# A change to a kernel

A Trainium2 kernel in raw Bass. Each change is traced through the code before it is run; then its result is given, and at the end why.

## The inputs

The reference program's inputs, by name, type and shape:

~~~text
L0_attn_x: float32 [8, 512, 128]
L0_attn_Wq: float32 [128, 1024]
L0_attn_Wk: float32 [128, 1024]
L0_attn_Wv: float32 [128, 1024]
L0_attn_pre_proj: float32 [16, 16]
L0_attn_post_proj: float32 [16, 16]
L0_attn_mem_k: float32 [16, 16, 64]
L0_attn_mem_v: float32 [16, 16, 64]
L0_attn_Wo: float32 [1024, 128]
L0_attn_bo: float32 [128]
L0_ffn_W1: float32 [8, 128, 256]
L0_ffn_b1: float32 [8, 256]
L0_ffn_W3: float32 [8, 128, 256]
L0_ffn_b3: float32 [8, 256]
L0_ffn_W2: float32 [8, 256, 128]
L0_ffn_b2: float32 [8, 128]
L0_ffn_Wg: float32 [128, 8]
L0_ffn_bg: float32 [8]
L0_ffn_Wf: float32 [128, 128]
L0_ffn_bf: float32 [128]
L1_attn_norm_w: float32 [128]
L1_attn_norm_b: float32 [128]
L1_attn_qkv_w: float32 [384, 128]
L1_attn_qkv_b: float32 [384]
L1_attn_proj_w: float32 [128, 128]
L1_attn_proj_b: float32 [128]
L1_ffn_Wr: float32 [128, 8]
L1_ffn_W1: float32 [8, 128, 512]
L1_ffn_b1: float32 [8, 512]
L1_ffn_W2: float32 [8, 512, 128]
L1_ffn_b2: float32 [8, 128]
~~~

## The kernel

This version passes the check below. Parts that the changes do not touch are left out, as marked.

~~~python
import itertools
from contextlib import ExitStack
import numpy as np
import concourse.bass as bass
from concourse import mybir
F32 = mybir.dt.float32
F32R = mybir.dt.float32r
U32 = mybir.dt.uint32
BF16 = mybir.dt.bfloat16
ALU = mybir.AluOpType
ACT = mybir.ActivationFunctionType
AX = mybir.AxisListType
P = 128
B, T, C = 8, 512, 128
NT = T // P
H, DH, NM = 16, 64, 16
HC = H * DH // P
NIT = H // 2
E0, HID0 = 8, 256
E1, HID1 = 8, 512
# ... lines 21 to 31 left out
UNITS = 2 * NT
# ... lines 33 to 43 left out
    def __init__(self, sem, per_row, preset=0):
        self.sem, self.per_row, self.preset = sem, per_row, preset
    def at(self, b, n):
        return b * self.per_row + (n + self.preset)
def build(nc, x, Wq, Wk, Wv, pre, post, mem_k, mem_v, Wo, bo, W1, b1, W3, b3, W2, b2, Wg, bg, Wf, bf,
          norm_w, norm_b, qkv_w, qkv_b, proj_w, proj_b, Wr, V1, c1, V2, c2, out, x0_slots, y0_slots, x_slots, y_slots):
    with ExitStack() as ctx:
# ... lines 51 to 57 left out
        tr = ps("tr", [P, 512])
        sa = ps("sa", [P, 512])
        mb = ps("mb", [P, 512])
# ... lines 61 to 64 left out
        bo_row = sb("bo_row", [1, 1, C])
        ones_row = sb("ones_row", [1, P])
# ... lines 67 to 75 left out
        wr = sb("wr", [P, E1])
# ... lines 77 to 79 left out
        before = sb("before", [P, P], BF16)
        ones_h = sb("ones_h", [P, P], BF16)
# ... lines 82 to 116 left out
        xn = xn_xn1[:, 0, :, :]
        xn1 = xn_xn1[:, 1, :, :]
        xnT = sb("xnT", [P, T])
# ... lines 120 to 128 left out
        wv = sb("wv", [P, NT, 2, C])
# ... lines 130 to 138 left out
        memT = sb("memT", [P, T])
        y0_pick = sb("y0_pick", [P, 2, NT, C])
        sg = sb("sg", [P, NT, C])
        xn1T = sb("xn1T", [P, T])
        lg1 = sb("lg1", [P, NT, E1])
# ... lines 144 to 146 left out
        pos = sb("pos", [P, NT, E1])
# ... lines 148 to 150 left out
        at = sb("at", [P, 4, PICKS])
# ... lines 152 to 157 left out
        def flat(a):
            return a[:, :, :].rearrange("p a n -> p (a n)")
# ... lines 160 to 243 left out
        def sig(name, per_row, preset=0):
            return Signal(sem(name), per_row, preset)
# ... lines 246 to 279 left out
        mem_kept = sig("mem_kept", NIT * UNITS, 4)
        g_ready = [sig("g0_ready", NIT), sig("g1_ready", NIT)]
        key_high = sig("key_high", NIT * 2)
        misc_ready = sig("misc_ready", NIT * 4)
        misc_free = sig("misc_free", NIT * 4)
        sc_ready = sig("sc_ready", NIT * UNITS)
        top_done = sig("top_done", NIT * UNITS)
        nmax_ready = sig("nmax_ready", NIT * UNITS)
        exp_done = sig("exp_done", NIT * UNITS)
        kept_ready = sig("kept_ready", NIT * UNITS, 4)
        rden_ready = sig("rden_ready", NIT * UNITS)
        attn_ready = sig("attn_ready", NIT * UNITS, 4)
        tr_ready = sig("tr_ready", NIT * UNITS, 4)
        attnT_ready = sig("attnT_ready", NIT * UNITS, 1)
        av_done = sig("av_done", NIT * UNITS, 4)
        xn_loaded = sig("xn_loaded", 16)
        xnT_ps = sig("xnT_ps", 1)
        xnT_ready = sig("xnT_ready", 1)
        x_high = sig("x_high", 1)
        x_low = sig("x_low", 1)
        memT_ps = sig("memT_ps", 2)
# ... lines 301 to 306 stand in the diff
        var_ready = sig("var_ready", 1)
        rstd_ready = sig("rstd_ready", 1)
        xn1_ready = sig("xn1_ready", 1)
        xn1_kept = sig("xn1_kept", 16)
        xn1T_ps = sig("xn1T_ps", 1)
        xn1T_ready = sig("xn1T_ready", 1)
        logit_ps = sig("logit_ps", 1)
        logit_ready = sig("logit_ready", 1)
        lg1_read = sig("lg1_read", 1)
# ... lines 316 to 359 left out
        mbs = [mb[:, :], bank(4)]
# ... lines 361 to 366 left out
        def keep_slot(a, u):
            return a[:, KEEP_AT[u % NT]:KEEP_AT[u % NT + 1]]
        def turn_slot(a, u):
            return a[:, TURN_AT[u % NT]:TURN_AT[u % NT + 1]]
# ... lines 371 to 376 stand in the diff
        def misc_done(b, it, name):
            return misc_ready.sem, misc_ready.at(b, entry(name, it))
        def misc_left(b, it, name):
            return misc_free.sem, misc_free.at(b, entry(name, it))
# ... lines 381 to 384 left out
        def _(sp):
# ... lines 386 to 389 left out
            def heads_by_half(a, half):
                return a.rearrange("(c two) k -> two c k", two=2)[half:half + 1].to_broadcast([DH, HC, H])
# ... lines 392 to 406 left out
            for h in range(P // NM):
                sp.dma_start(pre_row[h * NM:(h + 1) * NM], pre.rearrange("(g h) k -> h g k", g=2)[h:h + 1].to_broadcast(
# ... lines 409 to 414 left out
            small = [(wf, Wf), (b2T, b2), (bf_b[:, :], row(bf).partition_broadcast(P)),
                     (bo_row[:, 0, :], row(bo)), (qkv_raw, qkv_w), (projT[:, :], proj_w),
# ... lines 417 to 419 left out
                     (wr[:, :], Wr), (c1c[:, :, :], c1)]
# ... lines 421 to 425 left out
            sp.dma_start(x0_slots.rearrange("(p r) c -> p (r c)", p=P).rearrange("p (k n) -> p k n", n=T),
                         flat(sg).unsqueeze(1).to_broadcast([P, SLOTS0 * C // P // T, T])).then_inc(slots0_cleared, 16)
# ... lines 428 to 433 left out
            for i, b_ in enumerate((b1, b3)):
                sp.dma_start(b13_b[:, :, i * HID0:(i + 1) * HID0],
                             b_.rearrange("(a e) n -> a e n", a=1).to_broadcast([P, E0, HID0])).then_inc(biases_in, 16)
            sp.dma_start(x1_all.rearrange("p b (t c) -> p (b t) c", c=C), x.rearrange("b (t p) c -> p (b t) c", p=P)
                         ).then_inc(x1_in, 16)
            sp.dma_start(x_slots.rearrange("(p r) c -> p (r c)", p=P).rearrange("p (k n) -> p k n", n=T),
                         flat(sg).unsqueeze(1).to_broadcast([P, SLOTS * C // P // T, T])).then_inc(slots_cleared, 16)
# ... lines 441 to 454 left out
            def keep_xn1(b):
                sp.wait_ge(xn1_ready.sem, xn1_ready.at(b - 1, 1))
                sp.dma_start(xn_all[:, bass.ds(b - 1, 1), :].rearrange("p o n -> p (o n)"), flat(xn1)
                             ).then_inc(xn1_kept.sem, 16)
            def next_xn(b):
                sp.wait_ge(xnT_ps.sem, xnT_ps.at(b, 1))
                sp.dma_start(flat(xn), xn_all[:, bass.ds(b + 1, 1), :].rearrange("p o n -> p (o n)")
                             ).then_inc(xn_loaded.sem, 16)
            sp.dma_start(flat(xn), xn_all[:, 0, :]).then_inc(xn_loaded.sem, 16)
# ... lines 464 to 497 left out
        def _(pool):
# ... lines 499 to 526 left out
            pool.memset(ones_row[:, :], 1.0).then_inc(consts, 1)
# ... lines 528 to 558 left out
            for d in range(DUOS0):
# ... lines 560 to 563 left out
                pool.tensor_tensor(hu0[d % 2].rearrange("p (j n) -> p j n", j=2), hb0[d % 2][:, :, 0:HID0],
                                   hb0[d % 2][:, :, HID0:2 * HID0], ALU.mult).then_inc(hu0_ready, 1)
# ... lines 566 to 579 left out
            def next_g(it, k):
                pool.tensor_copy(k_hl[:, :, k, 0:NM], g_hl[:, it % NIT, k, :, :]).then_inc(g_ready[k].sem, 1)
# ... lines 582 to 594 left out
            def picks(b):
                def each(a):
                    return a.unsqueeze(1).to_broadcast([P, 2, NT, E1])
# ... lines 598 to 600 left out
                pool.nop(nofuse=True)
# ... lines 602 to 605 left out
                yield
                pool.tensor_tensor(as_picks(0), pick[:, :, :, :], each(pr1[:, :, :]), ALU.mult)
                pool.tensor_tensor(as_picks(1), pick[:, :, :, :], each(pos[:, :, :]), ALU.mult)
                pool.tensor_tensor(picked[:, 2, :, :], pick[:, :, :, :].rearrange("p k t e -> p (k t) e"),
                                   e_base[:, :].unsqueeze(1).to_broadcast([P, PICKS, E1]), ALU.mult)
                yield
# ... lines 612 to 616 left out
                yield
                pool.drain()
                pool.tensor_scalar(at[:, 0, :], of_pick[:, 1, :], float(CAP - 1), b_base[:, 0:1], ALU.min, ALU.add)
                pool.tensor_scalar(at[:, 1, :], of_pick[:, 1, :], float(CAP) - 0.5, THROWN, ALU.is_ge, ALU.mult)
# ... lines 621 to 623 left out
                pool.nop(nofuse=True)
                pool.tensor_tensor(p_pick[:, bass.ds(b - 1, 1), :].rearrange("p o n -> p (o n)"), of_pick[:, 0, :], at[:, 2, :], ALU.mult)
                yield
# ... lines 627 to 632 left out
                yield
            def scatter(n):
                pool.indirect_dma_start(
                    out=x_slots, out_offset=bass.IndirectOffsetOnAxis(ap=put_at[:, n:n + 1], axis=0),
                    in_=xn1[:, n % NT, :], in_offset=None, bounds_check=SLOTS - 1, oob_is_err=False
# ... lines 638 to 641 left out
            def normalise(b, n, u):
                t = u % NT
                src, dst = keep_slot(kept, u), turn_slot(attn, u)
                it, head = divmod(u, UNITS)
                pool.wait_ge(rden_ready.sem, rden_ready.at(b, n))
                pool.wait_ge(tr_ready.sem, tr_ready.at(b, n - 4))
                pool.nop(nofuse=True)
                pool.tensor_scalar(dst, src[:, NM:NM + P * (t + 1)], rden[:, t:t + 1], 1.0, ALU.mult, ALU.mult
                                   ).then_inc(attn_ready.sem, 1)
                if u == 0:
                    pool.wait_ge(memT_ps.sem, memT_ps.at(b, 0))
                    pool.nop(nofuse=True)
                pool.tensor_scalar(attn_mem[:, t, 2 * (it % NIT) + head // NT, :], src[:, 0:NM],
                                   rden[:, t:t + 1], 1.0, ALU.mult, ALU.mult).then_inc(mem_kept.sem, 1)
            def row(b, tail, last=False):
                def norm(it, u):
                    v = it * UNITS + u
                    normalise(b, v + 1, v)
                def gather0(n):
                    pool.indirect_dma_start(
                        out=y0_pick[:, n // NT, n % NT, :], out_offset=None, in_=y0_slots,
                        in_offset=bass.IndirectOffsetOnAxis(ap=put0[:, n:n + 1], axis=0)).then_inc(y0_taken.sem, 16)
                routing = picks(b) if tail else None
                for it in range(NIT):
                    for u in range(UNITS):
                        if it or u or tail:
                            norm(it, u - 1)
                        if not tail and it + 1 < NIT and u in (2, 5):
                            split_m(it + 1, int(u == 5))
                        if last and 1 <= it <= 4 and u == 5:
# ... lines 672 to 674 left out
                        if u == 0:
                            pool.wait_ge(sc_ready.sem, sc_ready.at(b, it * UNITS))
                            pool.nop(nofuse=True)
                            next_g(it, 1)
                        if u == 4:
                            pool.wait_ge(sc_ready.sem, sc_ready.at(b, it * UNITS + 4))
                            pool.nop(nofuse=True)
# ... lines 682 to 688 stand in the diff
                        if 1 <= it <= 4 and u in (3, 6):
                            gather0(2 * (it - 1) + (u == 6))
                        if tail and it == 1 and u == 2:
                            root(b)
                        if tail and (it, u) in ((5, 5), (5, 6), (5, 7), (6, 0), (6, 1)):
                            next(routing)
                        if tail and (it, u) in SCATTER_AT:
# ... lines 696 to 699 left out
            row(B - 1, True, last=True)
# ... lines 701 to 724 left out
        def _(act):
            def copied(dst, src, stage, scale=1.0):
                act.wait_ge(su_pe, stage)
                act.activation(dst, src, ACT.Copy, scale=scale).then_inc(su_act, 1)
            def folds(first, dst):
                with act.Fori(0, 2) as i:
                    for j in range(2):
                        act.wait_ge(chunk_read.sem, (2 * HC) * i + ((first + j + 2) * HC))
                        act.activation(dst[:, bass.ds(4 * i + 2 * j, 2), :, :].rearrange("p a k c -> p (a k c)"),
                                       bank(j), ACT.Copy).then_inc(fold_copied.sem, 1)
            for r in range(B):
# ... lines 736 to 738 left out
                act.activation(xn0T[r % 2], (tr, sa)[r % 2][:, :], ACT.Copy).then_inc(xn0T_ready, 1)
# ... lines 740 to 745 left out
            for half in range(2):
                for j in range(4):
                    rows, at = slice(half * DH, (half + 1) * DH), (2 * j + half) * NM
                    ins = act.activation(mem_k_diag[rows, :, j, at:at + NM], mem_kT[rows, :, j, :], ACT.Copy)
# ... lines 750 to 756 left out
            for q, src in enumerate((mb[:, :], bank(4), bank(0), bank(1))):
                copied(w2f[:, 2 * q:2 * q + 2, :, :].rearrange("p e m c -> p (e m c)"), src, 4 + q, scale=0.5)
            for q, src in enumerate((bank(3), sa[:, :])):
                copied(b2f_b[:, 4 * q:4 * q + 4, :].rearrange("p e c -> p (e c)"), src, 8 + q)
            def high0(q):
# ... lines 762 to 764 left out
                act.activation(x0T_hl[q % 2][0], tr[:, :], ACT.Copy).then_inc(x0T_high, 1)
# ... lines 766 to 770 left out
            def turned0(d):
# ... lines 772 to 774 left out
                act.activation(hh0T[d % 2], sa[:, :], ACT.Copy).then_inc(hh0T_ready, 1)
            def y0_out(q):
# ... lines 777 to 779 left out
                act.activation(y0_sb[q % 2], mbs[q % 2], ACT.Copy).then_inc(y0_copied, 1)
# ... lines 781 to 788 left out
                if d >= 4 and d % 2 == 0:
                    y0_out(d // 2 - 2)
            def evacuate(b, it, name, dst):
                act.wait_ge(*misc_done(b, it, name))
# ... lines 793 to 799 stand in the diff
                act.activation(x_hl[:, 0, :], xnT[:, :], ACT.Copy).then_inc(x_high.sem, 1)
            def keys(b, it, k):
                evacuate(b, it, f"keys{k}", k_hl[:, 0, k, NM:KEYS]).then_inc(key_high.sem, 1)
            def exps(b, n, u):
                t = u % NT
                src, w = score_slot(u)
                act.wait_ge(nmax_ready.sem, nmax_ready.at(b, n))
                act.activation(keep_slot(ex, u), src, ACT.Exp, bias=nmax[:, t:t + 1]).then_inc(exp_done.sem, 1)
            def turned(b, n, u):
                t = u % NT
                act.wait_ge(tr_ready.sem, tr_ready.at(b, n))
                act.wait_ge(av_done.sem, av_done.at(b, n - 4))
# ... lines 812 to 835 stand in the diff
                    turned(b, -2, -3)
                keys(b, 0, 0)
                if tail:
                    turned(b, -1, -2)
# ... lines 840 to 868 stand in the diff
            with act.Fori(1, B - 1) as b:
                row(b, True)
            row(B - 1, True, last=True)
            for u in (-3, -2, -1):
                turned(B, u + 1, u)
            for _ in row_tail(B):
                pass
            def high(e):
# ... lines 877 to 879 left out
                act.activation(xT_hl[e % 2][0][:, 0:T], tr[:, :], ACT.Copy)
                act.activation(xT_hl[e % 2][0][:, T:ROWS_E], sa[:, 0:P], ACT.Copy).then_inc(xT_ready.sem, 1)
# ... lines 882 to 893 left out
            def hnorm(r):
                act.wait_ge(hn_ready.sem, r + 1)
                act.wait_ge(hT_ps.sem, r + 1)
                act.activation(hnT[r % 2], bank(0), ACT.Copy).then_inc(hT_ready.sem, 1)
            hnorm(0)
            for r in range(B + 1):
                if r < B:
# ... lines 901 to 903 left out
                    act.activation(cw[:, r % 2, :], tr[:, 0:C], ACT.Exp, bias=cmax[:, r % 2:r % 2 + 1], scale=float(1.0 / np.sqrt(T))
# ... lines 905 to 910 left out
                if r < B:
                    act.wait_ge(cwT_ps.sem, r + 1)
                    act.activation(cwT[:, r % 2, :], sa[:, 0:C], ACT.Copy).then_inc(cwT_ready.sem, 1)
                    act.wait_ge(aT_ps.sem, r + 1)
                    act.activation(aT[r % 2], bank(2), ACT.Copy).then_inc(aT_ready.sem, 1)
        @block.vector
        def _(dve):
# ... lines 918 to 931 left out
            for t in range(BLOCKS):
# ... lines 933 to 935 left out
                ins = dve.tensor_scalar(xb, xb, mv[:, t, 0:1], rstd[:, t:t + 1], ALU.subtract, ALU.mult)
                if t % NT == NT - 1:
                    ins.then_inc(xn0_ready, 1)
            def top2(pr, lg, rank, red_, a, b_, ties, n, exps):
# ... lines 940 to 942 left out
                dve.tensor_tensor(lg, lg, red_.unsqueeze(2).to_broadcast([P, n, E0]), ALU.subtract).then_inc(exps[0], 1)
                dve.wait_ge(exps[1], exps[2])
# ... lines 945 to 948 left out
                dve.tensor_tensor(pr, pr, red_.unsqueeze(2).to_broadcast([P, n, E0]), ALU.mult)
                dve.drain()
                other = pr.unsqueeze(2).to_broadcast([P, n, E0, E0])
                own = pr.unsqueeze(3).to_broadcast([P, n, E0, E0])
# ... lines 953 to 1022 left out
            def scale_chunks(first, src, col):
                with dve.Fori(0, 2) as i:
                    for j in range(2):
                        for c in range(HC):
                            dve.wait_ge(chunk_read.sem, (2 * HC) * i + ((first + j) * HC + c + 1))
                            dve.nop(nofuse=True)
                            dve.tensor_tensor(scaled[:, c, :, :], src[:, c, :].unsqueeze(1).to_broadcast([P, 4, C]),
                                              col[:, c, bass.ds(8 * i + 4 * j, 4)].unsqueeze(2).to_broadcast([P, 4, C]),
                                              ALU.mult).then_inc(chunk_ready, 1)
# ... lines 1032 to 1035 left out
            for g in range(2):
                ins = dve.scalar_tensor_tensor(out=pre_mix[:, g, :, :], in0=pre_row[:, g, :].unsqueeze(2).to_broadcast([P, H, NM]),
                                               scalar=float(DH) ** -0.5,
                                               in1=same_slot.unsqueeze(1).to_broadcast([P, H, NM]), op0=ALU.mult, op1=ALU.mult)
# ... lines 1040 to 1045 left out
            dve.tensor_scalar(qkvT[:, :, :].rearrange("p a c -> p (a c)"), qkv_raw, norm_w_col, None, ALU.mult)
            dve.drain()
            for s in (mem_kept, kept_ready, attn_ready, tr_ready, attnT_ready, av_done):
# ... lines 1049 to 1051 left out
            def low0(q):
                dve.wait_ge(x0T_high, q + 1)
                dve.tensor_tensor(x0T_hl[q % 2][1], tr[:, :], x0T_hl[q % 2][0], ALU.subtract).then_inc(x0T_low, 1)
# ... lines 1055 to 1063 left out
            def silu0(d):
                dve.wait_ge(th0_ready, d + 1)
                dve.scalar_tensor_tensor(out=hh0[d % 2], in0=hh0[d % 2], scalar=1.0, in1=hu0[d % 2],
                                         op0=ALU.add, op1=ALU.mult).then_inc(hh0_ready, 1)
# ... lines 1068 to 1077 left out
            def x_lows(b):
                dve.wait_ge(x_high.sem, x_high.at(b, 1))
                dve.tensor_tensor(x_hl[:, 1, :], xnT[:, :], x_hl[:, 0, :], ALU.subtract).then_inc(x_low.sem, 1)
            def keys_low(b, it, k):
                dve.wait_ge(key_high.sem, key_high.at(b, 2 * it + k + 1))
                dve.nop(nofuse=True)
                dve.tensor_tensor(k_hl[:, 1, k, NM:KEYS], mb[:, :], k_hl[:, 0, k, NM:KEYS], ALU.subtract
                                  ).then_inc(misc_free.sem, 1)
            def top(b, n, u):
# ... lines 1087 to 1089 left out
                dve.nop(nofuse=True)
                dve.max(top8[:, t, :], src).then_inc(top_done.sem, 1)
                dve.wait_ge(top_done.sem, top_done.at(b, n))
                dve.tensor_scalar(nmax[:, t:t + 1], top8[:, t, 0:1], -1.0, None, ALU.mult
                                  ).then_inc(nmax_ready.sem, 1)
            def keep(b, n, u):
                t = u % NT
                src, w = score_slot(u)
                dve.wait_ge(exp_done.sem, exp_done.at(b, n))
                dve.wait_ge(mem_kept.sem, mem_kept.at(b, n - 4))
                dve.scalar_tensor_tensor(out=keep_slot(kept, u), in0=src, scalar=top8[:, t, 7:8],
                                         in1=keep_slot(ex, u), op0=ALU.is_ge, op1=ALU.mult,
                                         accum_out=den[:, t:t + 1]).then_inc(kept_ready.sem, 1)
                dve.wait_ge(kept_ready.sem, kept_ready.at(b, n))
                dve.reciprocal(rden[:, t:t + 1], den[:, t:t + 1]).then_inc(rden_ready.sem, 1)
            def row_tail(b):
                r = b - 1
                dve.wait_ge(y0_taken.sem, y0_taken.at(r, 16 * PICKS))
                for t in range(NT):
                    dve.scalar_tensor_tensor(out=facc[:, t, :], in0=y0_pick[:, 0, t, :], scalar=p0_pick[:, bass.ds(r, 1), t],
                                             in1=bf_b[:, :], op0=ALU.mult, op1=ALU.add)
                yield
                dve.drain()
                for t in range(NT):
                    ins = dve.scalar_tensor_tensor(out=facc[:, t, :], in0=y0_pick[:, 1, t, :],
                                                   scalar=p0_pick[:, bass.ds(r, 1), NT + t],
                                                   in1=facc[:, t, :], op0=ALU.mult, op1=ALU.add)
                ins.then_inc(z0_ready.sem, 1)
                yield
                dve.wait_ge(gate_tanh.sem, gate_tanh.at(r, 1))
# ... lines 1120 to 1129 stand in the diff
                dve.tensor_tensor(x1, flat(sg), x1, ALU.add)
                yield
                dve.drain()
                for t in range(NT):
                    dve.bn_stats(stats[:, t, :], x1_all[:, bass.ds(r, 1), t * C:(t + 1) * C].rearrange("p o n -> p (o n)"))
                yield
# ... lines 1136 to 1139 left out
                dve.tensor_scalar(veps[:, 0:NT], mv[:, 0:NT, 1], EPS, None, ALU.add).then_inc(var_ready.sem, 1)
                yield
                dve.wait_ge(rstd_ready.sem, rstd_ready.at(r, 1))
                for t in range(NT):
                    ins = dve.tensor_scalar(xn1[:, t, :], x1_all[:, bass.ds(r, 1), t * C:(t + 1) * C].rearrange("p o n -> p (o n)"),
# ... lines 1145 to 1154 stand in the diff
                                  ALU.subtract).then_inc(logit_ready.sem, 1)
                yield
                dve.wait_ge(gexp_done.sem, gexp_done.at(r, 1))
                dve.tensor_reduce(red[:, 0:NT], pr1[:, :, :], AX.X, ALU.add)
                dve.drain()
                dve.reciprocal(red[:, 0:NT], red[:, 0:NT])
                yield
                dve.drain()
                dve.tensor_tensor(pr1[:, :, :], pr1[:, :, :], red[:, 0:NT].unsqueeze(2).to_broadcast([P, NT, E1]), ALU.mult)
                yield
                dve.drain()
                other = pr1[:, :, :].unsqueeze(2).to_broadcast([P, NT, E1, E1])
                own = pr1[:, :, :].unsqueeze(3).to_broadcast([P, NT, E1, E1])
                dve.tensor_tensor(cmpa[:, :, :, :], other, own, ALU.is_gt)
                dve.tensor_tensor(cmpb[:, :, :, :], other, own, ALU.is_equal)
                yield
                dve.drain()
                dve.tensor_tensor(cmpb[:, :, :, :], cmpb[:, :, :, :],
                                  ties1[:, :, :].unsqueeze(1).to_broadcast([P, NT, E1, E1]), ALU.mult)
                yield
                dve.drain()
                dve.tensor_tensor(cmpa[:, :, :, :], cmpa[:, :, :, :], cmpb[:, :, :, :], ALU.add)
                yield
# ... lines 1178 to 1181 left out
                yield
                dve.wait_ge(scattered.sem, scattered.at(r, 16 * PICKS))
                dve.wait_ge(xn1_kept.sem, xn1_kept.at(r, 16))
                yield
            DVE_TAIL = {(0, 0): 1, (0, 1): 1, (0, 2): 1, (0, 3): 1, (0, 5): 1, (0, 7): 1, (1, 0): 1, (1, 3): 1,
                        (3, 3): 1, (3, 7): 1, (4, 0): 1, (4, 1): 1, (4, 2): 1, (4, 4): 1, (4, 6): 1, (7, 7): 1}
            def row(b, tail, last=False):
                rest = row_tail(b) if tail else None
                if tail:
                    keep(b, 0, -1)
                keys_low(b, 0, 0)
                for it in range(NIT):
                    for u in range(UNITS):
                        v = it * UNITS + u
# ... lines 1196 to 1207 stand in the diff
            dve.wait_ge(x1_in, 16)
            x_lows(0)
            row(0, False)
            with dve.Fori(1, B - 1) as b:
                row(b, True)
            row(B - 1, True, last=True)
            keep(B, 0, -1)
# ... lines 1215 to 1224 left out
            def low(e):
                dve.wait_ge(xT_ready.sem, e + 1)
                dve.tensor_tensor(xT_hl[e % 2][1][:, 0:T], tr[:, :], xT_hl[e % 2][0][:, 0:T], ALU.subtract)
                dve.tensor_tensor(xT_hl[e % 2][1][:, T:ROWS_E], sa[:, 0:P], xT_hl[e % 2][0][:, T:ROWS_E], ALU.subtract
# ... lines 1229 to 1235 left out
            def y_of(e):
# ... lines 1237 to 1240 left out
                dve.tensor_tensor(y_sb[e % 2][:, 0:NT, :], mbs[0].rearrange("p (s c) -> p s c", c=C),
                                  c2_e.to_broadcast([P, NT, C]), ALU.add)
                dve.tensor_tensor(y_sb[e % 2][:, NT:NS, :], mbs[1][:, 0:C].rearrange("p (s c) -> p s c", c=C),
                                  c2_e.to_broadcast([P, NS - NT, C]), ALU.add).then_inc(y_ready.sem, 1)
# ... lines 1245 to 1256 left out
            def hnorm(r):
# ... lines 1258 to 1260 left out
                for t in range(NT):
                    ins = dve.tensor_scalar(hn[r % 2][:, t, :], xn_all[:, r, t * C:(t + 1) * C], mv1[:, r, t, 0:1],
                                            rstd1[:, r, t:t + 1], ALU.subtract, ALU.mult)
# ... lines 1264 to 1266 left out
            for r in range(B + 1):
                last = r - 1
                if r < B:
                    dve.wait_ge(qk_ps.sem, r + 1)
                    for j in range(2):
                        ins = dve.tensor_tensor(
                            qk[r % 2][:, 2 * j:2 * j + 2, :, :].rearrange("p t a c -> p t (a c)"),
                            mbs[j].rearrange("p (t n) -> p t n", t=2),
                            qk_bias[:, :, :].rearrange("p a c -> p (a c)").unsqueeze(1).to_broadcast([P, 2, 2 * C]), ALU.add)
                    ins.then_inc(qk_ready.sem, 1)
                if r:
                    dve.wait_ge(proj_ps.sem, r)
                    dve.tensor_tensor(s1[last % 2], bank(3), s1[last % 2], ALU.add).then_inc(s1_ready.sem, 1)
                if r < B:
                    dve.wait_ge(cw_ps.sem, r + 1)
                    dve.tensor_reduce(cmax[:, r % 2:r % 2 + 1], tr[:, 0:C], AX.X, ALU.max)
                    dve.drain()
                    dve.tensor_scalar(cmax[:, r % 2:r % 2 + 1], cmax[:, r % 2:r % 2 + 1], float(-1.0 / np.sqrt(T)), None, ALU.mult
                                      ).then_inc(cmax_ready.sem, 1)
                    dve.tensor_tensor(s1[r % 2].rearrange("p (t c) -> p t c", t=NT), xn_all[:, r, :].rearrange("p (t c) -> p t c", t=NT),
                                      pb_b[:, :].unsqueeze(1).to_broadcast([P, NT, C]), ALU.add)
                if r + 1 < B:
                    hnorm(r + 1)
                if r:
                    got = y_pick[last % 3]
                    dve.wait_ge(taken[last % 3].sem, 16 * PICKS * (last // 3 + 1))
                    for t in range(NT):
                        dve.tensor_scalar(z[:, t * C:(t + 1) * C], got[:, 0, t, :], p_pick[:, last, t:t + 1], None, ALU.mult)
# ... lines 1295 to 1307 left out
                if r:
                    dve.wait_ge(z_tanh.sem, r)
                    dve.scalar_tensor_tensor(out=zg, in0=zg, scalar=1.0, in1=z, op0=ALU.add, op1=ALU.mult)
                    if last >= 2:
                        dve.wait_ge(stored[last % 2], 16 * (last // 2))
# ... lines 1313 to 1315 left out
                    dve.tensor_tensor(y_out[last % 2], zg, x1_all[:, last, :], ALU.add).then_inc(out_ready.sem, 1)
        @block.tensor
        def _(pe):
# ... lines 1319 to 1327 left out
            def turn(dst, src):
                for t in range(NT):
                    ins = pe.transpose(dst[:, t * P:(t + 1) * P], src[:, t * C:(t + 1) * C], ident[:, :])
                return ins
            pe.wait_ge(consts, 1)
            pe.wait_ge(loaded_v, 16 * N_V)
            for r in range(B + 1):
                if r < B:
# ... lines 1336 to 1338 left out
                    turn((tr, sa)[r % 2], xn_all[:, r, :]).then_inc(xn0T_ps, 1)
# ... lines 1340 to 1350 left out
            for t in range(BLOCKS):
                n = BLOCKS - t
                ins = pe.matmul(bank(2)[:, (t + 1) * E0:(BLOCKS + 1) * E0], ones_h[:, :],
                                chosen0[:, t:t + 1, :].to_broadcast([P, n, E0]), start=False, stop=(t == BLOCKS - 1),
                                skip_group_check=True)
# ... lines 1356 to 1379 left out
            for q, dst in enumerate((mb[:, :], bank(4), bank(0), bank(1))):
# ... lines 1381 to 1385 left out
            for q, dst in enumerate((bank(3), sa[:, :])):
                for j in range(4):
                    ins = pe.matmul(dst[:, j * C:(j + 1) * C], b2T[:, 4 * q + j:4 * q + j + 1].to_broadcast([P, P]), wf,
# ... lines 1389 to 1391 left out
            pe.matmul(bank(2)[:, 0:2 * C], norm_b_col.to_broadcast([P, P]), qkv_raw[:, 0:2 * C], start=True, stop=True)
# ... lines 1393 to 1396 left out
            def turned0(q):
# ... lines 1398 to 1400 left out
                turn(tr, xg0[q % 2].rearrange("p s c -> p (s c)")).then_inc(xg0_turned, 1)
# ... lines 1402 to 1416 left out
            def hh_turned0(d):
# ... lines 1418 to 1420 left out
                turn(sa, hh0[d % 2]).then_inc(hh0T_ps, 1)
# ... lines 1422 to 1445 left out
            def scores(b, n, u):
                t = u % NT
                it, k = u // UNITS, u % UNITS // NT
                dst, w = score_slot(u)
                if u % NT == 0:
                    pe.wait_ge(g_ready[k].sem, g_ready[k].at(b, it + 1))
                    pe.wait_ge(*misc_left(b, it, f"keys{k}"))
                pe.wait_ge(kept_ready.sem, kept_ready.at(b, n - 4))
                cut = w if w <= 512 else w - 256
                for lo, hi in ((0, cut), (cut, w)):
                    if lo == hi:
                        continue
                    for i, (a, m) in enumerate(PARTS):
                        pe.matmul(dst[:, lo:hi], x_hl[:, a, t * P:(t + 1) * P], k_hl[:, m, k, lo:hi],
# ... lines 1460 to 1469 stand in the diff
                ins.then_inc(tr_ready.sem, 1)
# ... lines 1471 to 1476 stand in the diff
                    ins = pe.matmul(sa[:, t * C:(t + 1) * C], src[:, j * P:(j + 1) * P], wv[:, j, k, :],
                                    start=False, stop=False, skip_group_check=True)
                ins.then_inc(av_done.sem, 1)
            def misc(b, it, name, guard, pieces):
                pe.wait_ge(*guard)
                for at, width, lhsT, rhs, start, stop in pieces:
                    ins = pe.matmul(mb[:, at:at + width], lhsT, rhs, start=start, stop=stop)
                ins.then_inc(misc_ready.sem, 1)
                return misc_left(b, it, name)
            def keys(b, it, k, guard, first):
                if first:
                    pe.wait_ge(mt_split, 2 * it + k + 1)
                return misc(b, it, f"keys{k}", guard, [(0, T, mt_hl[:, it, k, w, :], x_hl[:, m, :], i == 0, i == 2)
                                                       for i, (w, m) in enumerate(PARTS)])
            def values(b, it, k, guard):
                return misc(b, it, f"values{k}", guard, [(t * C, C, xnT[:, t * P:(t + 1) * P], n_all[:, it, k, :], True, True)
                                                         for t in range(NT)])
            def x_turned(b, guard):
                if guard is not None:
# ... lines 1496 to 1507 stand in the diff
            def mem_attend(b, g):
                pe.wait_ge(memT_ready.sem, memT_ready.at(b, g + 1))
                for t in range(NT):
                    ins = pe.matmul(sa[:, t * C:(t + 1) * C], memT[:, t * P:(t + 1) * P], r_all[:, g, :],
                                    start=False, stop=(g == 1), skip_group_check=True)
                return ins
            def xn1_turned(b, guard):
# ... lines 1515 to 1527 stand in the diff
                pe.wait_ge(*guard)
# ... lines 1529 to 1540 stand in the diff
                pe.wait_ge(x_low.sem, x_low.at(b, 1))
                guard = keys(b, 0, 0, guard, not tail)
                if tail:
                    turned(b, -1, -2)
                    attend(b, -2, -3)
# ... lines 1546 to 1567 stand in the diff
                                    turned(b, 0, -1)
                                    attend(b, -1, -2)
# ... lines 1570 to 1594 stand in the diff
            row(0, False)
            with pe.Fori(1, B - 1) as b:
                row(b, True)
            row(B - 1, True, last=True)
            for u in (-3, -2, -1):
# ... lines 1600 to 1606 stand in the diff
                pe.wait_ge(xg_loaded[e % 2], 16 * (e // 2 + 1))
                if e:
                    pe.wait_ge(xT_low.sem, e)
                for s in range(NS):
                    dst = tr[:, s * P:(s + 1) * P] if s < NT else sa[:, 0:P]
# ... lines 1612 to 1640 left out
            pe.wait_ge(*guard)
# ... lines 1642 to 1656 left out
            def hn_turned(r):
# ... lines 1658 to 1660 left out
                turn(bank(0), flat(hn[r % 2])).then_inc(hT_ps.sem, 1)
# ... lines 1662 to 1664 left out
            for r in range(B + 1):
# ... lines 1666 to 1683 left out
                if r < B:
# ... lines 1685 to 1687 left out
                    for t in range(NT):
                        ins = pe.matmul(tr[:, 0:C], qk[r % 2][:, t, 0, :], qk[r % 2][:, t, 1, :], start=(t == 0), stop=(t == NT - 1))
# ... lines 1690 to 1695 left out
                    pe.transpose(sa[:, 0:C], cw[:, r % 2, :], ident[:, :]).then_inc(cwT_ps.sem, 1)
# ... lines 1697 to 1732 left out
        args.append(nc.dram_tensor(name, (n, C), F32, kind="Internal").ap())
# ... lines 1734 to 1736 left out
~~~

## The check

Each version is built for the chip and then run in the instruction-level simulator with its race detector on. The run must end, and the outputs must be finite and agree with the reference within bounds. A version can fail by a data race, a semaphore race, a deadlock, NaN or inf, wrong values, a read of memory that it has not written, or a refusal by the build. The simulator fills memory that was never written with NaN and refuses most reads of bytes that still belong to an earlier tile.

## Change 1, to the kernel above

~~~diff
--- before.py
+++ after.py
@@ -301,6 +301,7 @@
         memT_ready = sig("memT_ready", 2)
         s0_ready = sig("s0_ready", 1)
         sa_read = sig("sa_read", 1)
+        s0_used = sig("s0_used", 1)
         y0_taken = sig("y0_taken", 16 * PICKS)
         z0_ready = sig("z0_ready", 1)
         gate_tanh = sig("gate_tanh", 1)
@@ -371,6 +372,8 @@
         def entry(name, it):
             if name == "keys0":
                 return 4 * it + 1 if it == 0 else 4 * it
+            if name == "values1" and it < 0:
+                return 0
             if name == "values1":
                 return 4 * it + 5 if it < NIT - 1 else 4 * it + 4
             return 4 * it + {"keys1": 2, "values0": 3}[name]
@@ -682,7 +685,7 @@
                             next_g(it + 1, 0)
                         if it == 0 and u == 7:
                             if tail:
-                                pool.wait_ge(z0_ready.sem, z0_ready.at(b - 1, 1))
+                                pool.wait_ge(s0_used.sem, s0_used.at(b - 1, 1))
                             pool.nop(nofuse=True)
                             pool.tensor_copy(put0[:, :], take0[:, bass.ds(b, 1), :].rearrange("p o n -> p (o n)"))
                             pool.drain()
@@ -793,7 +796,7 @@
                 return act.activation(dst, mb[:, :], ACT.Copy)
             def x_turned(b):
                 act.wait_ge(xnT_ps.sem, xnT_ps.at(b, 1))
-                act.activation(xnT[:, :], mb[:, :], ACT.Copy).then_inc(xnT_ready.sem, 1)
+                act.activation(xnT[:, :], tr[:, :], ACT.Copy).then_inc(xnT_ready.sem, 1)
             def x_highs(b):
                 act.wait_ge(xnT_ready.sem, xnT_ready.at(b, 1))
                 act.wait_ge(sc_ready.sem, sc_ready.at(b, 0))
@@ -812,24 +815,31 @@
                 act.activation(turn_slot(attnT, u), tr[:, 0:P * (t + 1)], ACT.Copy).then_inc(attnT_ready.sem, 1)
             def mem_turned(b, g):
                 act.wait_ge(memT_ps.sem, memT_ps.at(b, g + 1))
-                act.activation(memT[:, :], mb[:, :], ACT.Copy).then_inc(memT_ready.sem, 1)
+                act.activation(memT[:, :], tr[:, :], ACT.Copy).then_inc(memT_ready.sem, 1)
             def row_tail(b):
                 act.wait_ge(z0_ready.sem, z0_ready.at(b - 1, 1))
                 act.activation(sg[:, :, :], facc[:, :, :], ACT.Tanh, scale=0.5).then_inc(gate_tanh.sem, 1)
                 yield
                 mem_turned(b - 1, 1)
                 yield
+                act.wait_ge(s0_ready.sem, s0_ready.at(b - 1, 1))
+                act.activation(y0_pick[:, 0, :, :].rearrange("p t c -> p (t c)"), sa[:, :], ACT.Copy).then_inc(sa_read.sem, 1)
+                yield
                 act.wait_ge(xn1T_ps.sem, xn1T_ps.at(b - 1, 1))
-                act.activation(xn1T[:, :], mb[:, :], ACT.Copy).then_inc(xn1T_ready.sem, 1)
+                act.activation(xn1T[:, :], tr[:, :], ACT.Copy).then_inc(xn1T_ready.sem, 1)
+                yield
+                act.wait_ge(logit_ps.sem, logit_ps.at(b - 1, 1))
+                act.activation(lg1[:, :, :], tr[:, 0:NT * E1].rearrange("p (t e) -> p t e", t=NT), ACT.Copy
+                               ).then_inc(lg1_read.sem, 1)
                 yield
                 act.wait_ge(logit_ready.sem, logit_ready.at(b - 1, 1))
                 act.activation(pr1[:, :, :], lg1[:, :, :], ACT.Exp).then_inc(gexp_done.sem, 1)
                 yield
                 act.wait_ge(pos_ps.sem, pos_ps.at(b - 1, 1))
-                act.activation(pos[:, :, :].rearrange("p t e -> p (t e)"), mb[:, 0:NT * E1], ACT.Copy
+                act.activation(pos[:, :, :].rearrange("p t e -> p (t e)"), tr[:, 0:NT * E1], ACT.Copy
                                ).then_inc(pos_ready.sem, 1)
                 yield
-            ACT_TAIL = {(0, 1): 1, (0, 2): 1, (2, 2): 1, (3, 6): 1, (5, 2): 1}
+            ACT_TAIL = {(0, 0): 1, (0, 1): 1, (0, 2): 1, (2, 2): 1, (3, 2): 1, (3, 6): 1, (5, 2): 1}
             def row(b, tail, last=False):
                 rest = row_tail(b) if tail else None
                 if tail:
@@ -840,29 +850,29 @@
                 for it in range(NIT):
                     for u in range(UNITS):
                         v = it * UNITS + u
-                        if it == NIT - 1 and u == 7 and not last:
-                            x_highs(b + 1)
-                        exps(b, v + 1, v)
                         if it == 0 and u < 3:
                             if u == 0 and tail:
                                 turned(b, 0, -1)
                         else:
                             turned(b, v - 2, v - 3)
+                        if it == NIT - 1 and u == 7 and not last:
+                            x_highs(b + 1)
+                        exps(b, v + 1, v)
                         if u == 0:
                             keys(b, it, 1)
-                        if u == 1 or u == 6:
-                            k = int(u == 6)
+                        if u == 4 and it + 1 < NIT:
+                            keys(b, it + 1, 0)
+                        if u == 3 or (u == 7 and it + 1 < NIT) or (u == 4 and it == NIT - 1):
+                            k = int(u != 3)
                             act.wait_ge(av_done.sem, av_done.at(b, it * UNITS + (k - 1) * NT))
                             evacuate(b, it, f"values{k}", wv[:, :, k, :]).then_inc(misc_free.sem, 1)
-                            if it == NIT - 1 and u == 6 and not last:
-                                x_turned(b + 1)
-                        if u == 4 and it + 1 < NIT:
-                            keys(b, it + 1, 0)
-                        if it == 4 and u == 3:
-                            mem_turned(b, 0)
+                        if it == NIT - 1 and u == 5 and not last:
+                            x_turned(b + 1)
                         if tail:
                             for _ in range(ACT_TAIL.get((it, u), 0)):
                                 next(rest)
+                        if it == 4 and u == 2:
+                            mem_turned(b, 0)
             x_turned(0)
             x_highs(0)
             row(0, False)
@@ -1120,10 +1130,9 @@
                 dve.scalar_tensor_tensor(out=sg[:, :, :], in0=sg[:, :, :], scalar=1.0, in1=facc[:, :, :], op0=ALU.add, op1=ALU.mult)
                 yield
                 dve.drain()
-                dve.wait_ge(s0_ready.sem, s0_ready.at(r, 1))
-                dve.scalar_tensor_tensor(out=sg[:, :, :], in0=sg[:, :, :], scalar=0.5,
-                                         in1=sa[:, :].rearrange("p (t c) -> p t c", t=NT),
-                                         op0=ALU.mult, op1=ALU.mult).then_inc(sa_read.sem, 1)
+                dve.wait_ge(sa_read.sem, sa_read.at(r, 1))
+                dve.scalar_tensor_tensor(out=sg[:, :, :], in0=sg[:, :, :], scalar=0.5, in1=y0_pick[:, 0, :, :],
+                                         op0=ALU.mult, op1=ALU.mult).then_inc(s0_used.sem, 1)
                 yield
                 x1 = x1_all[:, bass.ds(r, 1), :].rearrange("p o n -> p (o n)")
                 dve.drain()
@@ -1145,10 +1154,7 @@
                                             mv[:, t, 0:1], rstd[:, t:t + 1], ALU.subtract, ALU.mult)
                 ins.then_inc(xn1_ready.sem, 1)
                 yield
-                dve.wait_ge(logit_ps.sem, logit_ps.at(r, 1))
-                dve.tensor_copy(lg1[:, :, :], mb[:, 0:NT * E1].rearrange("p (t e) -> p t e", t=NT)
-                                ).then_inc(lg1_read.sem, 1)
-                dve.drain()
+                dve.wait_ge(lg1_read.sem, lg1_read.at(r, 1))
                 dve.tensor_reduce(red[:, 0:NT], lg1[:, :, :], AX.X, ALU.max)
                 dve.drain()
                 dve.tensor_tensor(lg1[:, :, :], lg1[:, :, :], red[:, 0:NT].unsqueeze(2).to_broadcast([P, NT, E1]),
@@ -1196,12 +1202,12 @@
                         top(b, v + 1, v)
                         if it == NIT - 1 and u == 7 and not last:
                             x_lows(b + 1)
-                        if v:
-                            keep(b, v, v - 1)
                         if u == 1:
                             keys_low(b, it, 1)
                         if u == 5 and it + 1 < NIT:
                             keys_low(b, it + 1, 0)
+                        if v:
+                            keep(b, v, v - 1)
                         if tail:
                             for _ in range(DVE_TAIL.get((it, u), 0)):
                                 next(rest)
@@ -1460,10 +1466,10 @@
                                   start=(i == 0), stop=(i == 2 and hi < w), skip_group_check=True)
                 pe.matmul(dst[:, w - P:w], ident_h[:, :], causal[:, :], start=False, stop=True,
                           skip_group_check=True).then_inc(sc_ready.sem, 1)
-            def turned(b, n, u):
+            def turned(b, n, u, tr_left=None):
                 t = u % NT
                 pe.wait_ge(attn_ready.sem, attn_ready.at(b, n))
-                pe.wait_ge(attnT_ready.sem, attnT_ready.at(b, n - 1))
+                pe.wait_ge(*(tr_left or (attnT_ready.sem, attnT_ready.at(b, n - 1))))
                 src = turn_slot(attn, u)
                 for j in range(t + 1):
                     ins = pe.transpose(tr[:, j * P:(j + 1) * P], src[:, j * P:(j + 1) * P], ident[:, :])
@@ -1471,6 +1477,8 @@
             def attend(b, n, u):
                 t = u % NT
                 k = u % UNITS // NT
+                if t == 0:
+                    pe.wait_ge(*misc_left(b, u // UNITS, f"values{k}"))
                 pe.wait_ge(attnT_ready.sem, attnT_ready.at(b, n))
                 src = turn_slot(attnT, u)
                 for j in range(t + 1):
@@ -1496,12 +1504,13 @@
                     pe.wait_ge(*guard)
                 pe.wait_ge(xn_loaded.sem, xn_loaded.at(b, 16))
                 pe.nop(nofuse=True)
-                turn(mb, flat(xn)).then_inc(xnT_ps.sem, 1)
+                turn(tr, flat(xn)).then_inc(xnT_ps.sem, 1)
+                return xnT_ready.sem, xnT_ready.at(b, 1)
             def mem_turned(b, g, guard):
                 pe.wait_ge(*guard)
                 pe.wait_ge(mem_kept.sem, mem_kept.at(b, NIT * UNITS * (g + 1) // 2))
                 for t in range(NT):
-                    ins = pe.transpose(mb[:, t * P:(t + 1) * P],
+                    ins = pe.transpose(tr[:, t * P:(t + 1) * P],
                                        attn_mem[:, t, 8 * g:8 * g + 8, :].rearrange("p h m -> p (h m)"), ident[:, :])
                 ins.then_inc(memT_ps.sem, 1)
                 return memT_ready.sem, memT_ready.at(b, g + 1)
@@ -1515,13 +1524,13 @@
                 pe.wait_ge(*guard)
                 pe.wait_ge(xn1_ready.sem, xn1_ready.at(b - 1, 1))
                 pe.nop(nofuse=True)
-                turn(mb, flat(xn1)).then_inc(xn1T_ps.sem, 1)
+                turn(tr, flat(xn1)).then_inc(xn1T_ps.sem, 1)
                 return xn1T_ready.sem, xn1T_ready.at(b - 1, 1)
             def logits(b, guard):
                 pe.wait_ge(*guard)
                 pe.wait_ge(xn1T_ready.sem, xn1T_ready.at(b - 1, 1))
                 for t in range(NT):
-                    ins = pe.matmul(mb[:, t * E1:(t + 1) * E1], xn1T[:, t * P:(t + 1) * P], wr[:, :], start=True, stop=True)
+                    ins = pe.matmul(tr[:, t * E1:(t + 1) * E1], xn1T[:, t * P:(t + 1) * P], wr[:, :], start=True, stop=True)
                 ins.then_inc(logit_ps.sem, 1)
                 return lg1_read.sem, lg1_read.at(b - 1, 1)
             def positions(b, guard):
@@ -1529,12 +1538,13 @@
                 pe.wait_ge(chosen_ready.sem, chosen_ready.at(b - 1, 1))
                 for t in range(NT):
                     for s in range(t + 1):
-                        ins = pe.matmul(mb[:, t * E1:(t + 1) * E1], before[:, :] if s == t else ones_h[:, :],
+                        ins = pe.matmul(tr[:, t * E1:(t + 1) * E1], before[:, :] if s == t else ones_h[:, :],
                                         chosen[:, s, :], start=(s == 0), stop=(s == t))
                 ins.then_inc(pos_ps.sem, 1)
                 return pos_ready.sem, pos_ready.at(b - 1, 1)
             def row(b, tail, last=False):
-                guard = (xnT_ready.sem, xnT_ready.at(b, 1))
+                guard = (misc_free.sem, misc_free.at(b, 0)) if tail else (xnT_ready.sem, xnT_ready.at(b, 1))
+                tr_left = None
                 if tail:
                     turned(b, -2, -3)
                     attend(b, -3, -4)
@@ -1546,22 +1556,11 @@
                 for it in range(NIT):
                     for u in range(UNITS):
                         v = it * UNITS + u
-                        if u == 6:
+                        scores(b, v + 1, v)
+                        if u == 3:
+                            guard = values(b, it, 0, guard)
+                        if u == 7 and it + 1 < NIT:
                             guard = values(b, it, 1, guard)
-                        if it == NIT - 1 and u == 7 and not last:
-                            x_turned(b + 1, guard)
-                        if tail and (it, u) == (2, 2):
-                            guard = xn1_turned(b, guard)
-                        if tail and (it, u) == (3, 2):
-                            guard = logits(b, guard)
-                        if tail and (it, u) == (5, 2):
-                            guard = positions(b, guard)
-                        if u == 3:
-                            if it == 0 and tail:
-                                mem_attend(b - 1, 1).then_inc(s0_ready.sem, 1)
-                            if it == 4:
-                                guard = mem_turned(b, 0, guard)
-                        scores(b, v + 1, v)
                         if it == 0 and u < 3:
                             if tail:
                                 if u == 0:
@@ -1570,25 +1569,37 @@
                                 if u == 1:
                                     attend(b, 0, -1)
                                 if u == 2:
-                                    guard = mem_turned(b - 1, 1, guard)
+                                    mem_attend(b - 1, 1).then_inc(s0_ready.sem, 1)
                         else:
-                            turned(b, v - 2, v - 3)
+                            turned(b, v - 2, v - 3, tr_left)
+                            tr_left = None
+                            if v == 4:
+                                if tail:
+                                    pe.wait_ge(sa_read.sem, sa_read.at(b - 1, 1))
+                                    pe.nop(nofuse=True)
+                                pe.matmul(sa[:, :], ones_row[:, :], bo_row[:, :, :].to_broadcast([1, NT, C]),
+                                          start=True, stop=False, skip_group_check=True)
                             if v >= 4:
                                 attend(b, v - 3, v - 4)
-                        if it == 0 and u == 3:
-                            if tail:
-                                pe.wait_ge(sa_read.sem, sa_read.at(b - 1, 1))
-                                pe.nop(nofuse=True)
-                            pe.matmul(sa[:, :], ones_row[:, :], bo_row[:, :, :].to_broadcast([1, NT, C]),
-                                      start=True, stop=False, skip_group_check=True)
                         if u == 0:
                             guard = keys(b, it, 1, guard, not tail)
-                        if u == 1:
-                            guard = values(b, it, 0, guard)
-                        if u == 4 and it + 1 < NIT:
-                            guard = keys(b, it + 1, 0, guard, not tail)
+                        if u == 4:
+                            guard = keys(b, it + 1, 0, guard, not tail) if it + 1 < NIT else values(b, it, 1, guard)
                         if it == 4 and u == 7:
                             mem_attend(b, 0)
+                        turned_by = (attnT_ready.sem, attnT_ready.at(b, v - 2))
+                        if tail and v == 1:
+                            tr_left = mem_turned(b - 1, 1, (attnT_ready.sem, attnT_ready.at(b, 0)))
+                        if it == 4 and u == 2:
+                            tr_left = mem_turned(b, 0, turned_by)
+                        if tail and (it, u) == (2, 2):
+                            tr_left = xn1_turned(b, turned_by)
+                        if tail and (it, u) == (3, 2):
+                            tr_left = logits(b, turned_by)
+                        if tail and (it, u) == (5, 2):
+                            tr_left = positions(b, turned_by)
+                        if it == NIT - 1 and u == 5 and not last:
+                            tr_left = x_turned(b + 1, turned_by)
             pe.wait_ge(y0_copied, GROUPS0)
             pe.wait_ge(hh0T_ready, DUOS0)
             x_turned(0, None)
@@ -1600,7 +1611,7 @@
                 turned(B, u + 1, u)
                 attend(B, u, u - 1)
             attend(B, 0, -1)
-            guard = mem_turned(B - 1, 1, misc_left(B - 1, NIT - 1, "values1"))
+            guard = mem_turned(B - 1, 1, (attnT_ready.sem, attnT_ready.at(B, 0)))
             mem_attend(B - 1, 1).then_inc(s0_ready.sem, 1)
             guard = positions(B, logits(B, xn1_turned(B, guard)))
             def turned_in(e):
~~~

### Trace

1. Hunks in order.
- New signal `s0_used`, 1 per row.
- `entry("values1", it<0)` gives 0.
- Pool's wait at (0,7) moves from `z0_ready` to `s0_used`.
- ACT `x_turned`, `mem_turned`, xn1T and pos copies read `tr` instead of `mb`. New ACT copies: `sa` to `y0_pick[:,0]` (`sa_read`), and logits from `tr` to `lg1` (`lg1_read`). `ACT_TAIL` goes to 7 entries.
- ACT row: `turned` before `exps`; values at u=3 and u=7 (u=4 in it=7); `x_turned` at (7,5); `mem_turned(b,0)` at (4,2).
- DVE: takes s0 from `y0_pick[:,0]`, waits `lg1_read`, and `keys_low` precedes `keep`.
- PE: `turned` takes `tr_left`; `attend` waits for values when t==0; the side work goes to `tr`; row order and row guard change; the epilogue guard changes.

2. Is the `mb` numbering still the issue order? Per it the PE now issues keys1 (u=0), values0 (u=3), keys0 of it+1 (u=4), values1 (u=7). Entries for it=0: 1, 2, 3, 4, 5; for it=1: 6, 7, 8, 9; for it=7: keys0 28 and values1(6) 29, then 30, 31, 32 with values1 at u=4. Total 32 = `NIT * 4`. Every piece after the first waits on its predecessor's `misc_left`, so increments from DVE and ACT come one at a time and no count is met early. A row with tail starts on `misc_free.at(b, 0)` = 32b, the previous row's values1.

3. The new wait in `attend`. Unit 0 at v=4: `misc_left(b,0,"values0")` = 3, evacuated by ACT at u=3. Unit 4 at v=8: count 5, evacuated at u=7. Unit 56 at v=60: 31. Unit 60 is `attend(b+1,-3,-4)`: t=0, k=1, `u // UNITS` = -1, entry 0, count 32(b+1). All were issued on the PE earlier. The reverse direction: ACT waits `av_done` at 8it-4 for k=0, whose last old reader is unit 8it-5 with exactly that n; for k=1 it waits 8it, reached on the PE at v=8it+3, before u=7. For it=7, u=4 needs 56, reached at v=59. `wv` is covered both ways.

4. `tr` is now shared. Could a side write land before ACT has copied a transposed block, or the reverse? At (2,2), v=18: `turned(b,16,15)`, `attend`, then `xn1_turned` guarded by `attnT_ready.at(b, 16)`, which is ACT's copy of that block. The next `turned(b,17,16,tr_left)` waits `xn1T_ready`. (3,2) returns `lg1_read`, (5,2) `pos_ready`, (4,2) `memT_ready`, (7,5) `xnT_ready.at(b+1,1)` consumed at v=62. At v=1 the guard is `attnT_ready.at(b,0)`, and no `turned` runs at v=2, so v=3 consumes `tr_left`. ACT alone reads `tr` in these rows. The small start=True groups in `tr` run one after another, and `first_mm` clears bits, not data (the PSUM page of the Trainium skill), so finished columns survive.

5. ACT order against PE. At v=18 ACT runs `turned(16)`, `exps`, then the tail's xn1T: same order as the PE. At v=34, `mem_turned` follows `turned(32)`. At v=61, `turned(59)` then `x_turned`. The seven tail yields map to (0,0), (0,1), (0,2), (2,2), (3,2), (3,6), (5,2): tanh, memT, s0, xn1T, lg1, exp, pos.

6. Does tanh at (0,0) hang on DVE's z0 at (0,1)? Before that tail ACT has done `turned(0)`, `exps(1)` and `keys(b,0,1)`. DVE at v=1 needs `sc_ready` 2, `key_high` 2 and `exp_done` 1. The PE reaches scores 2 after keys1, whose guard is keys0's DVE release. No link needs ACT past that tail, so z0 arrives.

7. The rest of the row head. PE v=1: `mem_turned(b-1,1)` needs `mem_kept` of n=0, from Pool at v=0. Pool's unit 0 waits `memT_ps` 2b, supplied by that same PE step. PE v=2: `mem_attend` waits ACT's memT at (0,1). ACT (0,2) copies `sa`; DVE (0,3) uses it; the PE at v=4 waits `sa_read` before `start=True` on `sa`. No PE instruction at v=3 writes `sa`: `attend` starts at v>=4. Closed.

8. `y0_pick[:,0]` gets a new writer. Its old reader is DVE's first facc pass at (0,0); ACT has waited on `z0_ready`, raised after a drain by a later DVE instruction. Its next writer is `gather0` at it>=1, behind Pool's `s0_used` wait at (0,7), and `s0_used` sits on the DVE instruction that reads it. `s0_used.at(b-1,1)` = b, and r=b-1 has raised it to b. DVE (0,3) depends on ACT (0,2), both well before (0,7). The DVE now has two SBUF inputs, both full-partition tiles starting at partition 0, and the copy out of `sa` is fp32 of 512 columns: legal.

9. DVE with `keys_low` before `keep`: a cycle? At u=1 DVE waits for ACT `keys(it,1)` at v=8it, which follows `turned(8it-2)` and `exps(8it+1)`. Those need keep n=8it-2 and top n=8it+1, both already issued. At u=5, ACT's keys0 at v=8it+4 needs `turned` n=8it+2 and values0. Both are behind earlier DVE work. No cycle.

10. End of row, v=63. PE: scores 64 (`kept_ready` 60), then `turned(61)`. ACT: `turned(61)`, `x_highs` (`sc_ready` 64), then `exps(64)`. DVE: top 64, `x_lows`, then keep 63. attn n=61 comes from Pool at v=61. Nothing waits for keep 63 before `x_lows`. `xnT` is overwritten by ACT at (7,5), after its own evacuation of values1 at (7,4), the last PE reader; `x_hl` is rewritten only after score 64.

11. `lg1`: ACT writes it at (3,2); DVE waits `lg1_read` at (3,3), then logits are subtracted and `logit_ready` releases ACT's Exp at (3,6). The previous row's DVE readers finished before that row's `logit_ready`, which ACT waited on. The dropped drain ordered only the DVE copy, now gone.

12. Edges. `x_turned(0, None)` now writes `tr` after `y0_copied` and `hh0T_ready`; the last setup readers of `tr` feed the x0T products behind those outputs, though the PE waits in lines 1402 to 1445 are left out. The epilogue runs `mem_turned` after `attnT_ready.at(B,0)`, then xn1, logits and positions, each on the previous evacuation. `turned_in(0)` itself waits on `xg_loaded` alone, but it stands behind the printed `pe.wait_ge(*guard)`. Is ACT's pos copy still reading? Routing of the last row takes `pos` into the scatter offsets, and the expert input comes from those slots, so a load of complete slots follows `pos_ready`. The SP lines are left out, but the printed `pe.wait_ge(*guard)`, on the `pos_ready` that `positions` returns, gives the order.

13. Weighing: no fault was found. The riskiest access is the shared `tr` bank between `turned` and the side transposes; `pe.wait_ge(*(tr_left or (attnT_ready.sem, attnT_ready.at(b, n - 1))))` with `turned_by` closes it. The unseen edges in step 12 are the remaining doubt. The expectation is that the check is passed.

Verdict before the run: it passes the check (chance of passing: 86 in 100).

### Result

The version passed the check. It also gave the right result on a Trainium2 chip.

## Why change 1 passed

A near version failed with a data race:

~~~text
RaceCondition: Single-core race (core 0)
READ(wv) without proper synchronization with prior op WRITE(wv) which is Activation instruction #153, but this READ is only synchronized with Activation instructions through #151.
Prior Instruction I-4259 : ACT Activation wait:S[misc_ready]>=3 out=[dt.float32@wv_set:[[1024, 128], [256, 4], [1, 128]]] in=[dt.float32@mb_set:[[512, 128], [1, 512]], 0, 1, 0] func=ActivationFunctionType.Copy  update:S[misc_free]++1
[cut]
~~~

From that version to this one:

~~~diff
--- before.py
+++ after.py
@@ -373,4 +373,6 @@
             if name == "keys0":
                 return 4 * it + 1 if it == 0 else 4 * it
+            if name == "values1" and it < 0:
+                return 0
             if name == "values1":
                 return 4 * it + 5 if it < NIT - 1 else 4 * it + 4
@@ -1476,4 +1478,6 @@
                 t = u % NT
                 k = u % UNITS // NT
+                if t == 0:
+                    pe.wait_ge(*misc_left(b, u // UNITS, f"values{k}"))
                 pe.wait_ge(attnT_ready.sem, attnT_ready.at(b, n))
                 src = turn_slot(attnT, u)
~~~

The weakest place is the PE's read of `wv` in `attend`. ACT now runs `turned(b, v - 2, v - 3)` and `exps` before it evacuates `values0` at `u == 3`. For unit 0 the PE, at v=4, waits `attnT_ready` for n=1. ACT raises that in its v=3 turn, two instructions before it writes `wv`, so the count says nothing about `wv`. In the kernel before change 1 ACT evacuated `values0` at `u == 1`, before that turn, so the same wait covered the write.

`pe.wait_ge(*misc_left(b, u // UNITS, f"values{k}"))` restores the order with count 3. Unit 4 is alike: `turned` n=5 precedes the evacuation at `u == 7`, and the count is 5.

The near version lacks this wait. Its message fits: the write is ACT #153, `wait:S[misc_ready]>=3`, which is `values0` of the first trip, while the read is ordered only through #151, likely the turn, with the Exp between.

`if name == "values1" and it < 0:` belongs with it. For unit -4 the old formula gives 4·(-1)+5 = 1, a release by `keys_low(b, 0, 0)` that the PE enables only later, so the new wait would hang (not run).

The rule, that a wait covers only what precedes its increment, comes from the code and the message.

The trace in hindsight. Step 3 decided it: it tied unit 0 to count 3, unit 4 to 5, unit 56 to 31 and unit 60 to 32(b+1), and checked the reverse waits on `av_done`. It did not state that `attnT_ready` alone no longer covers `wv`, which the near version shows. Step 13 put the shared `tr` bank first; the near run failed on `wv`, which step 3 had closed. Step 12 rested on left-out lines for the setup readers of `tr`; the pass settles those for the simulator, and the chip run adds a right result.

To carry over. When an engine's evacuation copy is moved behind another of its signalled instructions, recheck each reader that relied on the earlier signal, and recompute the new wait's count for carried-over units with negative indices.
